# A change to a kernel

A Trainium2 kernel in Tile. Each change is traced through the code before it is run; then its result is given, and at the end why.

## The inputs

From the reference program:

~~~python
kernel_name = 'mk_perceiver_d2_seqx_r4_81c5ff'
~~~

The reference program's inputs, by name, type and shape:

~~~text
x: float32 [16, 64, 256]
ctx_1024: float32 [16, 1601, 256]
mask_BxS2_if0: int32 [16, 1601]
L0_xattn_Wk: float32 [256, 256]
L0_xattn_bk: float32 [256]
L0_xattn_Wv: float32 [256, 256]
L0_xattn_bv: float32 [256]
L0_xattn_Wq: float32 [256, 256]
L0_xattn_bq: float32 [256]
L0_xattn_Woff: float32 [80, 256]
L0_xattn_boff: float32 [80]
L0_xattn_Wo: float32 [256, 256]
L0_xattn_bo: float32 [256]
L0_attn_Wq: float32 [256, 256]
L0_attn_bq: float32 [256]
L0_attn_Wk: float32 [256, 256]
L0_attn_bk: float32 [256]
L0_attn_Wv: float32 [256, 256]
L0_attn_bv: float32 [256]
L0_attn_Wo: float32 [256, 256]
L0_attn_bo: float32 [256]
L0_attn_layerscale: float32 [256]
L0_ffn_router_scale: float32 [256]
L0_ffn_router_w: float32 [256, 8]
L0_ffn_gating_w: float32 [8, 2, 512, 256]
L0_ffn_linear_w: float32 [8, 512, 256]
L0_ffn_per_expert_scale: float32 [8]
L1_xattn_Wq: float32 [256, 1024]
L1_xattn_Wk: float32 [256, 1024]
L1_xattn_Wv: float32 [256, 1024]
L1_xattn_Wk_ip: float32 [256, 1024]
L1_xattn_Wv_ip: float32 [256, 1024]
L1_xattn_Wo: float32 [1024, 256]
L1_xattn_bo: float32 [256]
L1_attn_in_proj_w: float32 [512, 256]
L1_attn_conv_w: float32 [256, 4]
L1_attn_conv_b: float32 [256]
L1_attn_x_proj_w: float32 [33, 256]
L1_attn_A_log: float32 [256, 16]
L1_attn_D_param: float32 [256]
L1_attn_out_proj_w: float32 [256, 256]
L1_ffn_router_w: float32 [32, 256]
L1_ffn_router_bias: float32 [32]
L1_ffn_gate_w: float32 [32, 128, 256]
L1_ffn_up_w: float32 [32, 128, 256]
L1_ffn_down_w: float32 [32, 256, 128]
L1_ffn_sgate_w: float32 [512, 256]
L1_ffn_sup_w: float32 [512, 256]
L1_ffn_sdown_w: float32 [256, 512]
~~~

## The kernel

This version passes the check below. Parts that the changes do not touch are left out, as marked.

~~~python
import math
from contextlib import ExitStack
import concourse.bass as bass
import concourse.tile as tile
from concourse import mybir
from concourse._compat import with_exitstack
from concourse.masks import make_identity
F32 = mybir.dt.float32
I32 = mybir.dt.int32
AF = mybir.ActivationFunctionType
ALU = mybir.AluOpType
AX = mybir.AxisListType
PSUM = bass.MemoryType.PSUM
DRAM = bass.MemoryType.DRAM
P = 128
B, S, D = 16, 64, 256
M = 1601
KC = D // P
# ... lines 19 to 21 left out
HU = 4
APART, AFTER = 16.0, 42.0
RP = 4
E0, HID0, TOP0 = 8, 512, 2
H1, HD1, INNER, TEXT = 16, 64, 1024, 77
IMG = M - TEXT
NHP = H1 // 2
CM = IMG // P
CR = IMG - CM * P
NCH = CM + 1
NB = NCH // 4
NST, NCONV = 16, 4
E1, HID1, TOP1, HS1 = 32, 128, 4, 512
NPAIR = B * S // P
# ... lines 36 to 41 stand in the diff
BIAS_A = [("bkv", 512), ("bq", 256), ("boff", NS), ("bo", 256), ("abqkv", 768), ("abo", 256),
          ("als", 256), ("pes", E0), ("xbo", 256)]
@with_exitstack
def perceiver_kernel(ctx: ExitStack, tc: tile.TileContext, a: dict, out: bass.AP):
    nc = tc.nc
    def mk(pool, shape, tag, dtype=F32, bufs=None):
        return pool.tile(list(shape), dtype, tag=tag, name=tag, bufs=bufs)
    const = ctx.enter_context(tc.tile_pool(name="const", bufs=1))
    small = ctx.enter_context(tc.tile_pool(name="small", bufs=3))
    dram = ctx.enter_context(tc.tile_pool(name="dram", bufs=1, space=DRAM))
    ident = mk(const, [P, P], "ident")
    make_identity(nc, ident)
    x4 = mk(const, [P, NPAIR, D], "x4")
# ... lines 55 to 59 left out
    def mm(o, pairs):
        for i, (l, r) in enumerate(pairs):
            nc.tensor.matmul(o, lhsT=l, rhs=r, start=i == 0, stop=i == len(pairs) - 1)
    def layer_norm(pairs, tag):
        n = len(pairs)
        mv = mk(small, [P, n, 2], f"mv{n}")
        for i, (x, _) in enumerate(pairs):
# ... lines 67 to 74 left out
        for i, (x, o) in enumerate(pairs):
# ... lines 76 to 107 left out
    def bank():
        return mk(pmm, [P, 512], "mm")
# ... lines 110 to 117 left out
    def load(pool, tag, src, shape, bufs=None):
# ... lines 119 to 121 left out
    def normed(tiles, tag, pool):
        xn = mk(pool, [P, len(tiles), D], tag + "n", bufs=1)
        layer_norm([(x4[:, j, :], xn[:, i, :]) for i, j in enumerate(tiles)], tag)
        return xn
    def turned(xn, n, tag, pool):
        xt = mk(pool, [P, KC, n * P], tag + "t", bufs=1)
        for i in range(0, n, 2):
            m = min(2, n - i)
            tp = transposes([xn[:, i + t, k * P : (k + 1) * P] for k in range(KC) for t in range(m)])
            nc.scalar.copy(
                xt[:, :, i * P : (i + m) * P].rearrange("p k (t n) -> p k t n", n=P),
                tp[:, : KC * m, :].rearrange("p (k t) n -> p k t n", t=m),
            )
        return xt
    def biases(pool, tag, names, src):
        at, i0, o = 0, None, {}
# ... lines 138 to 147 left out
        for _ in range(n):
            next(z, None)
    def drain(z):
        for _ in z:
            pass
    def chain(gens):
        for z in gens:
            yield from z() if callable(z) else z
# ... lines 156 to 164 left out
    xw = sx.enter_context(tc.tile_pool(name="xw", bufs=1))
# ... lines 166 to 170 left out
    cvs = {}
    sgp = ExitStack()
    tc.swap_default_side()
    gp = sgp.enter_context(tc.tile_pool(name="gp", bufs=2))
# ... lines 175 to 193 left out
    nc.scalar.dma_start(out=x4, in_=a["x"].rearrange("(t p) d -> p t d", p=P))
# ... lines 195 to 197 left out
    wq = load(sp, "wq", a["wqT"].rearrange(kp, p=P), [P, KC, D], 1)
    woff = load(sp, "woff", a["woffT"].rearrange(kp, p=P), [P, KC, NS], 1)
    bqc = load(sp, "bqc", a["bq"].rearrange("(k p) -> p k", p=P), [P, KC], 1)
    qp = mk(gp, [P, NPAIR, D], "qp", bufs=1)
    wt = mk(gp, [P, NPAIR, NS, 2], "wt", bufs=1)
    ix = mk(gp, [P, NPAIR, NS], "ix", I32, bufs=1)
    qb = mk(gp, [P, NPAIR, H0], "qb", bufs=1)
# ... lines 205 to 208 left out
    for j in range(2):
        r = slice(j * S, (j + 1) * S)
        nc.gpsimd.iota(qi[r].rearrange("p (h k) -> p h k", h=H0), [[0, H0], [1, NK]], base=LEFT, channel_multiplier=1)
        nc.gpsimd.iota(hi[r].rearrange("p (h k) -> p h k", h=H0), [[M, H0], [0, NK]], base=j * M * H0, channel_multiplier=0)
    lt, sgn, la, nla, il, zl = (mk1(NPAIR, n) for n in ("lt", "sgn", "la", "nla", "il", "zl"))
    qref, hbase = mk1(NS, "qref"), mk1(NS, "hbase")
    def lengths():
# ... lines 216 to 225 left out
        pl = bank()
        dge = dg.rearrange("p (j two) -> p two j", two=2)
        for j in range(2):
            nc.tensor.matmul(pl[j * S : (j + 1) * S, :NPAIR], lhsT=ones, rhs=dge[:, j, :], start=True, stop=True)
        nc.vector.tensor_copy(lt, pl[:, :NPAIR])
# ... lines 231 to 234 left out
        nc.vector.reciprocal(il, la)
        nc.vector.tensor_scalar(zl, il, 0.0, None, ALU.mult)
        yield
# ... lines 238 to 244 stand in the diff
            pq = bank()
            mm(pq[:, :D], [(xt[:, k, t * P : (t + 1) * P], wq[:, k, :]) for k in range(KC)])
            nc.vector.tensor_tensor(qp[:, t0 + t, :], pq[:, :D], bias["bq"], ALU.add)
        qt = mk(sp, [P, KC, TOK], "qt", bufs=1)
        for e in range(KC):
            pq = bank()
            mm(pq[:, :TOK], [(wq[:, k, e * P : (e + 1) * P], xt[:, k, :]) for k in range(KC)])
            nc.vector.tensor_scalar(qt[:, e, :], pq[:, :TOK], bqc[:, e : e + 1], None, ALU.add)
# ... lines 253 to 256 left out
        for t in range(TG):
            j = t0 + t
            c = slice(j, j + 1)
            po = bank()
            mm(po[:, :NS], [(qt[:, e, t * P : (t + 1) * P], woff[:, e, :]) for e in range(KC)])
            xs, us = x_[:, t, :], u[:, t, :]
            nc.vector.tensor_tensor(xs, po[:, :NS], bias["boff"], ALU.add)
# ... lines 264 to 281 left out
        wg_ = wt[:, t0 : t0 + TG]
# ... lines 283 to 288 left out
        for t in range(TG):
            j = t0 + t
            nc.vector.tensor_scalar(wt[:, j], wt[:, j], zl[:, j : j + 1], None, ALU.add)
            nc.vector.tensor_tensor(f0[:, t, :], f0[:, t, :], hbase, ALU.add)
        nc.vector.tensor_scalar(ix[:, t0 : t0 + TG, :], f0, float(2 * HD0), None, ALU.mult)
        for t in range(TG):
            y = mk(gp, [P, D], "pr", bufs=1)
            nc.vector.tensor_tensor(
                y.rearrange("p (h d) -> p h d", d=HD0), qp[:, t0 + t, :].rearrange("p (h d) -> p h d", d=HD0),
                bias["bkv"].rearrange("p (h e) -> p h e", h=H0)[:, :, :HD0], ALU.mult,
            )
            nc.vector.tensor_reduce(qb[:, t0 + t, :], y.rearrange("p (h d) -> p h d", d=HD0), AX.X, ALU.add)
        yield
    def keys_values():
        held = kv = None
# ... lines 304 to 319 left out
        for i, (b, m0, r) in enumerate(spans):
            w = min(P, M - m0)
            cx = cxs.pop(i)
# ... lines 323 to 341 left out
    units = [(j, h0) for j in range(NPAIR) for h0 in range(0, H0, HU)]
    gts = {}
    def gather(k):
        i, half = divmod(k, 2)
        j, h0 = units[i]
        if half == 0:
# ... lines 348 to 350 left out
        c0 = h0 * NK + half * n
        ig = mk(gp, [P, n], "ig", I32, bufs=4)
        nc.vector.tensor_copy(ig, ix[:, j, c0 : c0 + n])
        for s in range(n):
            nc.gpsimd.indirect_dma_start(
                out=gf[:, (half * n + s) * 4 * HD0 : (half * n + s + 1) * 4 * HD0],
                out_offset=None,
                in_=tables[j],
                in_offset=bass.IndirectOffsetOnAxis(ap=ig[:, s : s + 1], axis=1),
            )
    def attend(i):
        j, h0 = units[i]
        if j not in cvs:
            cvs[j] = mk(const, [P, D], "cv", bufs=4)
        cv = cvs[j]
        n = HU * NK
        hs = slice(h0, h0 + HU)
        gt = gts.pop(i)
        w = wt[:, j, h0 * NK : h0 * NK + n, :].rearrange("p (h k) c -> p h (k c)", k=NK)
# ... lines 370 to 373 left out
        s2 = mk(gp, [P, HU, 2 * NK], "s2")
        nc.vector.tensor_reduce(s2, pr, AX.X, ALU.add)
        nc.vector.tensor_tensor(s2, s2, qb[:, j, hs].unsqueeze(2).to_broadcast([P, HU, 2 * NK]), ALU.add)
        nc.vector.tensor_tensor(s2, s2, w, ALU.mult)
        sc = mk(gp, [P, HU, NK], "sc")
        nc.vector.tensor_reduce(sc, s2.rearrange("p h (k c) -> p h k c", c=2), AX.X, ALU.add)
# ... lines 380 to 388 left out
        nc.vector.tensor_tensor(
            s2.rearrange("p h (k c) -> p h k c", c=2),
# ... lines 391 to 394 left out
        nc.vector.tensor_tensor(pr, gt[:, :, :, HD0:], s2.unsqueeze(3).to_broadcast(sh), ALU.mult)
        c4 = cv[:, h0 * HD0 : (h0 + HU) * HD0].rearrange("p (h d) -> p h d", d=HD0)
        nc.vector.tensor_reduce(c4, pr.rearrange("p h j d -> p h d j"), AX.X, ALU.add)
        nc.vector.tensor_reduce(mx, s2, AX.X, ALU.add)
# ... lines 399 to 405 left out
    def texts(tp_):
        rows = B * TEXT
        nt = (rows + P - 1) // P
        txs = [mk(tp_, [P, 4, D], "vtw", bufs=3) for _ in range(0, nt, 4)]
        for b in range(B):
            r = b * TEXT
            while r < (b + 1) * TEXT:
# ... lines 413 to 428 left out
        for c in range(nt):
# ... lines 430 to 435 left out
        for q in range(B // 4):
            for hp in range(NHP):
                if hp % 4 == 0:
                    kt = mk(tp_, [P, 4, n4], "kts", bufs=2)
                pk = bank()
                mm(pk[:, :n4], [(wkt[:, k, hp * P : (hp + 1) * P], tt[:, k, q * n4 : (q + 1) * n4]) for k in range(KC)])
                nc.scalar.copy(kt[:, hp % 4, :], pk[:, :n4])
                if hp % 4 == 3:
                    for i in range(4):
                        nc.sync.dma_start(out=ktd[q * 4 + i, :, hp - 3 : hp + 1, :], in_=kt[:, :, i * TEXT : (i + 1) * TEXT])
                if hp % 2:
                    yield
        for c in range(nt):
            w = min(P, rows - c * P)
            v = mk(tp_, [P, INNER], "vtw", bufs=3)
            for h in range(2):
                pv = bank()
                mm(pv[:w], [(tt[:, k, c * P : c * P + w], wvt[:, k, h * 512 : (h + 1) * 512]) for k in range(KC)])
                nc.scalar.copy(v[:w, h * 512 : (h + 1) * 512], pv[:w])
            nc.sync.dma_start(out=vtd[c * P : c * P + w, :], in_=v[:w])
# ... lines 456 to 462 stand in the diff
        def __init__(self, pool, nt, ne, top):
            self.pool, self.nt, self.ne, self.top = pool, nt, ne, top
            self.nb = blocks_of(nt, ne, top)
            self.rank, self.mask, self.gate = (mk(pool, [P, nt, ne], t, bufs=1) for t in ("rank", "mask", "gate"))
# ... lines 467 to 470 left out
            self.col, self.tok = mk(pool, [P, P], "col", I32, bufs=1), mk(pool, [P, nt], "tok", I32, bufs=1)
            nc.gpsimd.iota(self.col, [[1, P]], base=0, channel_multiplier=0)
            nc.gpsimd.iota(self.tok, [[P, nt]], base=0, channel_multiplier=1)
        def number(self, j):
            ne = self.ne
            nc.vector.tensor_tensor_scan(self.rank[:, j, :], self.on[:, :ne], self.mask[:, j, :], 0.0, ALU.mult, ALU.add)
            nc.vector.tensor_tensor(self.rank[:, j, :], self.rank[:, j, :], self.mask[:, j, :], ALU.mult)
        def floor(self, y):
# ... lines 479 to 481 left out
            nc.vector.tensor_copy(yf, yi)
            nc.vector.tensor_tensor(y, yf, y, ALU.is_gt)
# ... lines 484 to 493 stand in the diff
            nc.vector.tensor_copy(pos.rearrange("p t e -> p (t e)"), pc)
            run_ = mk(rp, [P, nt + 1, ne], "run", bufs=1)
            nc.vector.tensor_scalar(run_[:, 0, :], on[:, :ne], 0.0, None, ALU.mult)
            for t in range(nt):
                nc.vector.tensor_tensor(run_[:, t + 1, :], pt_[:, t * ne : (t + 1) * ne], run_[:, t, :], ALU.add)
            nc.vector.tensor_tensor(pos, pos, run_[:, :nt, :], ALU.add)
            yield
            own, end, base = (mk(rp, [P, ne], t, bufs=1) for t in ("nb", "end", "base"))
            nc.vector.tensor_scalar(own, run_[:, nt, :], float(P - 1), 1.0 / P, ALU.add, ALU.mult)
            self.floor(own)
            nc.vector.tensor_tensor_scan(end, on[:, :ne], own, 0.0, ALU.mult, ALU.add)
            nc.vector.tensor_tensor(base, end, own, ALU.subtract)
            nc.vector.scalar_tensor_tensor(pos, base.unsqueeze(1).to_broadcast(sh), float(P), pos, ALU.mult, ALU.add)
            sl, bk, self.w = (mk(rp, [P, top, nt], t, bufs=1) for t in ("slf", "bk", "gk"))
            tmp = mk(rp, sh, "tmp", bufs=1)
            for k in range(top):
# ... lines 510 to 512 left out
            tk, cf = mk(rp, [P, nt], "tokf", bufs=1), mk(rp, [P, P], "colf", bufs=1)
            nc.vector.tensor_copy(tk, self.tok)
            nc.vector.tensor_copy(cf, self.col)
            nc.vector.tensor_scalar(end, end, tk[:, :1], None, ALU.is_le)
            ev = mk(rp, [P, 1], "ev", bufs=1)
            nc.vector.tensor_reduce(ev, end, AX.X, ALU.add)
            nc.vector.tensor_scalar(ev, ev, float(ne - 1), None, ALU.min)
            yield
            pe = bank()
            nc.tensor.matmul(pe[:1, :nb], lhsT=ev[:nb], rhs=ident[:nb, :nb], start=True, stop=True)
            self.slot = mk(rp, [P, top, nt], "sli", I32, bufs=1)
            nc.vector.tensor_copy(self.slot, sl)
            nc.vector.tensor_scalar(bk, sl, 1.0 / P, None, ALU.mult)
            self.floor(bk)
            nc.vector.scalar_tensor_tensor(sl, bk, -float(P), sl, ALU.mult, ALU.add)
            self.expert = mk(rp, [1, nb], "evr", I32, bufs=1)
# ... lines 529 to 545 stand in the diff
            for k in range(top):
                nc.vector.scalar_tensor_tensor(tmp, self.rank, float(k + 1), self.gate, ALU.is_equal, ALU.mult)
                nc.vector.tensor_reduce(self.w[:, k, :].unsqueeze(2), tmp, AX.X, ALU.add)
    def combine(ep, tb, t0, yd, done, ahead=5):
        jobs = [(t, k) for t in range(tb.nt) for k in range(tb.top)]
        ys = {}
        def fetch(i):
            if i < len(jobs):
                t, k = jobs[i]
                y = ys[i] = mk(ep, [P, D], "yk", bufs=ahead + 1)
                nc.gpsimd.indirect_dma_start(
                    out=y, out_offset=None, in_=yd,
                    in_offset=bass.IndirectOffsetOnAxis(ap=tb.slot[:, k, t : t + 1], axis=0),
                )
        for i in range(ahead):
            fetch(i)
        yield
        for i, (t, k) in enumerate(jobs):
            fetch(i + ahead)
            xs = x4[:, t0 + t, :]
            nc.vector.scalar_tensor_tensor(xs, ys.pop(i), tb.w[:, k, t : t + 1], xs, ALU.mult, ALU.add)
# ... lines 567 to 575 stand in the diff
        wo = wload(a["woT"].rearrange(kp, p=P), [P, KC, D])
# ... lines 577 to 590 stand in the diff
            nc.vector.tensor_tensor(xs, xs, bs["bo"], ALU.add)
# ... lines 592 to 618 stand in the diff
                r = slice(j * S, (j + 1) * S)
                sg = mk(lp, [P, S], "sg")
                nc.vector.tensor_scalar(sg[r], ps[r, r], 1.0 / math.sqrt(D), -math.log(S), ALU.mult, ALU.add)
# ... lines 622 to 628 stand in the diff
                    pv[:, e * P : (e + 1) * P],
                    lhsT=qkv[:, t, 2 * D + e * P : 2 * D + (e + 1) * P],
                    rhs=att[t], start=True, stop=True,
                )
            ot = mk(lp, [P, KC, P], "ct")
# ... lines 634 to 662 stand in the diff
            nc.vector.tensor_scalar(l, pr[:, :E0], ss[:, t : t + 1], 1.0 / math.sqrt(D), ALU.mult, ALU.mult)
            p = softmax_rows(l, E0, "0")
# ... lines 665 to 671 stand in the diff
            nc.vector.tensor_tensor(c, p, m, ALU.mult)
            rn = mk(lp, [P, 1], "rn")
            rz = mk(lp, [P, 1], "rz")
# ... lines 675 to 679 left out
            yield
        if tb is not None:
            return
# ... lines 683 to 709 stand in the diff
            held = (e, act, lin)
        second(*held)
        yield
    def gelus(lp, tb):
        nh = HID0 // 2
        xs, st = {}, {}
        def fetch(i):
            if i >= tb.nb:
                return
            if i % 4 == 0:
                m = min(4, tb.nb - i)
                st["ev"] = mk(lp, [1, 4], "ev4", I32, bufs=2)
                nc.vector.tensor_copy(st["ev"][:, :m], tb.expert[:, i : i + m])
            x = mk(lp, [P, D], "xb", bufs=2)
            nc.gpsimd.indirect_dma_start(
                out=x, out_offset=None, in_=x0d, in_offset=bass.IndirectOffsetOnAxis(ap=tb.row[:, i : i + 1], axis=0)
            )
            v = nc.sync.value_load(st["ev"][0:1, i % 4 : i % 4 + 1], min_val=0, max_val=E0 - 1)
            w = []
            for hf in range(2):
                w.append(load(lp, "w", a["gate0"][bass.ds(v, 1), hf].rearrange("o (k p) i h -> p (o k) i h", p=P), [P, KC, 2, nh], 5))
            w.append(load(lp, "w", a["lin0"][bass.ds(v, 1)].rearrange("o (c p) d -> p (o c) d", p=P), [P, HID0 // P, D], 5))
            xs[i] = (x, w)
        def turn(i):
            if i < tb.nb:
                x, w = xs.pop(i)
                tp = transposes([x[:, k * P : (k + 1) * P] for k in range(KC)])
                xt = mk(lp, [P, KC, P], "xbt", bufs=2)
                nc.scalar.copy(xt, tp[:, :KC, :])
                st[i] = (xt, w)
        def second(i, act, lin):
            po = bank()
            mm(po[:, :D], [(act[:, c, :], lin[:, c, :]) for c in range(HID0 // P)])
            y = mk(lp, [P, D], "yb", bufs=2)
            nc.scalar.copy(y, po[:, :D])
            nc.scalar.dma_start(out=y0d[i * P : (i + 1) * P, :], in_=y)
        fetch(0)
        fetch(1)
        yield
        turn(0)
        held = None
        for i in range(tb.nb):
            xt, w = st.pop(i)
            act = mk(lp, [P, HID0 // P, P], "bact", bufs=2)
            for hf in range(2):
                ph = bank().rearrange("p (c i n) -> p c i n", c=2, i=2)
                for c in range(2):
                    for h in range(2):
                        mm(ph[:, c, h, :], [(w[hf][:, k, h, c * P : (c + 1) * P], xt[:, k, :]) for k in range(KC)])
# ... lines 759 to 763 left out
                gl = mk(lp, [P, 2, P], "gl")
                nc.scalar.activation(gl, ph[:, :, 0, :], AF.Gelu_apprx_tanh)
                nc.vector.tensor_tensor(act[:, 2 * hf : 2 * hf + 2, :], gl, ph[:, :, 1, :], ALU.mult)
# ... lines 767 to 771 left out
    class Cross:
        def __init__(self, xc):
# ... lines 774 to 777 left out
            self.xn, self.pe = {}, {}
# ... lines 779 to 787 left out
        def text_loads(self, b):
            if b >= B:
                return
            self.kt[b] = load(self.xp, "kt", ktd[b], [P, NHP, TEXT], 1)
# ... lines 792 to 796 left out
        def turn(self, b):
# ... lines 798 to 800 left out
            ct = self.ctx[b] = mk(self.xc, [P, KC, NCH * P], "cT", bufs=1)
# ... lines 802 to 813 left out
        def queries(self, t, part):
# ... lines 815 to 820 left out
            else:
                xt = self.xn.pop(t)
# ... lines 823 to 848 left out
        def text_turn(self, b, h):
            if b >= B:
                return
            if h == 0:
                self.ptt[b] = mk(self.xp, [P, NHP, P], "ptt", bufs=2)
            pe = self.pe.pop((b, h))
            tp = transposes([pe[:, i, :] for i in range(4)], TEXT)
            nc.scalar.copy(self.ptt[b][:TEXT, h * 4 : h * 4 + 4, :], tp[:TEXT])
        def fold(self, n):
            if n >= B * NHP:
                return
            b, hp = divmod(n, NHP)
            w = self.w[b, hp // 4]
            rhs = qbds[b // 2 % 2][:, hp, b % 2].rearrange("p h q -> p (h q)")
            pf = bank()
            for k in range(KC):
                nc.tensor.matmul(pf[:, k * P : (k + 1) * P], lhsT=w[:, hp % 4, k * P : (k + 1) * P], rhs=rhs,
# ... lines 866 to 868 left out
        def out(self, n):
            if n < 0:
                return
            b, hp = divmod(n, NHP)
            t, bb = divmod(b, 2)
            if t not in self.yt:
                self.yt[t] = mk(self.xp, [P, NHP, 2, S], "yt", bufs=2)
            ot = self.ot.pop(n)
            py = bank()
            for h in range(2):
                r = slice(h * HD1, (h + 1) * HD1)
                cols = slice(hp * P + h * HD1, hp * P + (h + 1) * HD1)
                mm(py[r, :S], [(self.vt[b][:TEXT, cols], self.ptt[b][:TEXT, hp, r])]
                   + [(wvi[:, k, cols], ot[:, k, r]) for k in range(KC)])
            nc.scalar.copy(self.yt[t][:, hp, bb, :], py[:, :S])
        def project(self, t):
            if t < 0:
                return
            yt = self.yt.pop(t)
            po = bank()
            for q4 in range(2):
                w = load(xw, "wq", a["xwo"][q4 * 512 : (q4 + 1) * 512, :].rearrange("(c p) d -> p c d", p=P), [P, 4, D], 2)
                for c in range(4):
                    nc.tensor.matmul(
                        po[:, :D], lhsT=yt[:, q4 * 4 + c].rearrange("p b q -> p (b q)"), rhs=w[:, c, :],
                        start=q4 + c == 0, stop=q4 * 4 + c == NHP - 1,
                    )
            xs = x4[:, t, :]
            nc.vector.tensor_tensor(xs, xs, xbo, ALU.add)
            nc.vector.tensor_tensor(xs, po[:, :D], xs, ALU.add)
        def product(self, n, part, po):
            b = n // NHP
            pt, cn = pts[n % 2], self.cn[b]
            for c in range(part * 4, part * 4 + 4):
                w = P if c < CM else CR
                nc.tensor.matmul(po, lhsT=pt[:w, c, :], rhs=cn[:w, c, :], start=c == 0, stop=c == NCH - 1)
        def turn_out(self, n):
            if n < 0:
                return
            os_ = self.os.pop(n)
# ... lines 909 to 915 stand in the diff
            last = B * NHP
            live = n < last
            old = 0 <= n - 1 < last
            if live:
                ct, qf = self.ctx[b], self.qf.pop(n)
                mp_ = mk(self.xp, [P, NB, P], "mp", bufs=1)
                st = []
            for i in range(NB):
                if live:
                    s = big().rearrange("p (c n) -> p c n", n=P)
                    for c in range(4):
                        j = (i * 4 + c) * P
                        mm(s[:, c, :], [(ct[:, k, j : j + P], qf[:, k, :]) for k in range(KC)])
                    st.append(s)
                if live:
                    nc.vector.tensor_reduce(mp_[:, i, :], s.rearrange("p c n -> p n c"), AX.X, ALU.max)
                    if i:
# ... lines 933 to 938 stand in the diff
                self.out(n - 2)
            if hp == NHP - 1:
                self.turn(b + 1)
            if old:
                po = bank()[:, : D + 1]
                self.product(n - 1, 0, po)
            if live:
                tm = bank()
# ... lines 947 to 949 left out
            if mid is not None:
                next(mid, None)
            tick(4.3)
            if old:
                self.product(n - 1, 1, po)
            if live:
                mb = bank()
# ... lines 957 to 961 left out
            if live:
# ... lines 963 to 967 left out
                    nc.vector.tensor_tensor(o, st[i][:, :m, :], mc.to_broadcast([P, m, P]), ALU.subtract)
                    nc.scalar.activation(o, o, AF.Exp)
# ... lines 970 to 975 stand in the diff
                nc.vector.reciprocal(rc, po[:, D:])
                os_ = self.os[n - 1] = mk(self.xp, [P, D], "os", bufs=1)
                nc.vector.tensor_scalar(os_, po[:, :D], rc, None, ALU.mult)
            if hp == 0:
                self.weights(b, 1)
                self.text_loads(b + 1)
            if hp == 1 and b >= 1:
                self.loads(b + 1)
            if hp == 4:
                self.weights(b + 1, 0)
            if bb == 1 and hp in (0, 1, 2):
                self.queries(t + 1, hp)
            if hp == 3:
                self.text(b + 1, 0)
            elif hp == 4:
                self.text(b + 1, 1)
                self.text_turn(b + 1, 0)
            elif hp == 5:
                self.text_turn(b + 1, 1)
            if bb == 0 and hp == 2:
                self.project(t - 1)
            if side is not None:
                next(side, None)
            tick(4.3)
# ... lines 1000 to 1020 left out
    NS2 = TOK // S
    rows_d = [mk(dram, [NR, TOK], f"rows{g}") for g in range(NG)]
    class Ssm:
        def __init__(self, mp):
# ... lines 1025 to 1028 left out
            self.cw = load(mp, "cw", a["mconv"].rearrange(kp, p=P), [P, KC, NCONV])
# ... lines 1030 to 1036 left out
        def group(self, g, wide=None):
            mp, w_in, w_xp, w_out, cw, cb, dp, al = (
                self.mp, self.w_in, self.w_xp, self.w_out, self.cw, self.cb, self.dp, self.al)
            tiles = range(g * TG, (g + 1) * TG)
            sh = [P, KC, TOK]
            xn = normed(tiles, "m", mp)
            yield
            xt = turned(xn, TG, "m", mp)
# ... lines 1045 to 1112 left out
            for n in range(NST):
                i = n - n % 2
                pb, pc = bc[i]
# ... lines 1116 to 1132 left out
            for t in range(TG):
                po = bank()
# ... lines 1135 to 1141 left out
    class Route:
# ... lines 1143 to 1148 left out
        def scores(self, xt, t, mask, gate):
            rp = self.rp
# ... lines 1151 to 1173 left out
        def group(self, g):
            xn = normed(range(g * TG, (g + 1) * TG), "m", self.mp)
            nc.sync.dma_start(out=xnd[g * TOK : (g + 1) * TOK, :].rearrange("(t p) d -> p t d", p=P), in_=xn)
            yield
            xt = self.xt[:, :, g * TOK : (g + 1) * TOK]
# ... lines 1179 to 1186 left out
    def sparse(ep, tb):
        AHEAD = 5
        xb, yb = {}, {}
# ... lines 1190 to 1207 left out
        def turn(i):
# ... lines 1209 to 1212 left out
            xt = mk(ep, [P, KC, P], "xbt", bufs=3)
            nc.scalar.copy(xt, tp[:, :KC, :])
            st[i] = (xt, wg, wd)
        def hidden(i):
            xt, wg, wd = st.pop(i)
            ph = big()[:, : 2 * P].rearrange("p (i n) -> p i n", i=2)
# ... lines 1219 to 1224 left out
        def down(i):
# ... lines 1226 to 1228 left out
            po = bank()
# ... lines 1230 to 1262 left out
    def dense(tiles, ep, xt, experts, side, gw=None, routers=(), after=None, lead=0):
        nt, t0 = len(tiles), tiles[0]
# ... lines 1265 to 1268 left out
        def second(e, act, wd):
            for i in range(0, nt, 2):
                po = bank().rearrange("p (t d) -> p t d", t=2)
                for t in range(2):
                    mm(po[:, t, :], [(act[:, (i + t) * P : (i + t + 1) * P], wd)])
                if e < 0:
                    xs = x4[:, t0 + i : t0 + i + 2, :]
                    nc.vector.tensor_tensor(xs, po, xs, ALU.add)
                else:
                    for t in range(2):
                        xs = x4[:, t0 + i + t, :]
                        nc.vector.scalar_tensor_tensor(xs, po[:, t, :], gw[:, i + t, e : e + 1], xs, ALU.mult, ALU.add)
        held = None
        for e in experts:
            wg, wd = have.pop(e) if e in have else experts_part(ep, e)
            act = mk(ep, [P, nn], f"act{nt}", bufs=3)
            for c0 in range(0, nn, 384):
                cw = min(384, nn - c0)
                pg, pu = big()[:, :cw], big()[:, :cw]
                mm(pg, [(wg[:, k, 0, :], xt[:, k, c0 : c0 + cw]) for k in range(KC)])
                mm(pu, [(wg[:, k, 1, :], xt[:, k, c0 : c0 + cw]) for k in range(KC)])
                if held and c0 == 0:
                    second(*held)
                sl = mk(ep, [P, cw], f"sl{nt}", bufs=2)
                swiglu(act[:, c0 : c0 + cw], sl, pg, pu)
                if routers:
                    next(routers[0], None)
                next(side, None)
            if routers:
                drain(routers.pop(0))
            held = (e, act, wd)
            if after is not None and e == experts[1]:
                next(after)
        second(*held)
    attends = chain([(lambda i=i: attend(i)) for i in range(len(units))])
    pace = {"now": 0.0, "open": False, "gather": 0.0, "k": 0, "sub": 0, "due": {}}
    def attended():
        return pace["sub"] // 2
    def tick(us):
        pace["now"] += us
        now = pace["now"]
        k = pace["k"]
        if pace["open"] and now >= pace["gather"] and k < 2 * len(units) and k // 2 < attended() + 4:
            gather(k)
            pace["due"][k // 2] = now + AFTER
            pace["k"] = k + 1
            pace["gather"] = now + APART
        i = attended()
        if i < len(units) and pace["k"] > 2 * i + 1 and now >= pace["due"][i]:
            next(attends)
            pace["sub"] += 1
    ET = mybir.EngineType
    with tc.manual_schedule(engines={ET.PE, ET.DVE, ET.Activation}):
# ... lines 1322 to 1324 left out
            nc.gpsimd.memset(z[:, CM, :], 0.0)
        nc.sync.dma_start(out=rsc, in_=a["rscale"].rearrange("(k p) -> p k", p=P))
        nc.sync.dma_start(out=rws, in_=a["router0"].rearrange(kp, p=P))
# ... lines 1328 to 1335 stand in the diff
                run(early)
            if s == 14:
                pace["open"] = True
            tick(3.9)
            if s >= 18 and next(text, True) is None:
                tick(2.4)
            if s == 60:
                drain(text)
                stx.close()
                tc.swap_default_side()
                slp = ExitStack()
                lp = slp.enter_context(tc.tile_pool(name="lp", bufs=2))
# ... lines 1348 to 1371 stand in the diff
        while attended() < len(units):
            cr.step()
        sgp.close()
        tc.swap_default_side()
        slp = ExitStack()
# ... lines 1377 to 1387 stand in the diff
        sm_ = ExitStack()
        rp = sm_.enter_context(tc.tile_pool(name="rp", bufs=1))
        mp = sm_.enter_context(tc.tile_pool(name="mp", bufs=1))
        tc.swap_default_side()
        ssm = Ssm(mp)
        rt = Route(rp, mp)
        for g in range(NG - 1):
            side = chain([ssm.begin] * (g == 0) + [ssm.group(g), rt.group(g)] + [rt.tb.slots] * (g == NG - 2))
            while cr.n < 32 * g + 35:
                cr.step()
            while side.gi_frame and cr.n < B * NHP + 3:
                cr.step(side if g or cr.n % 2 else None, side)
            drain(side)
        while cr.n < B * NHP + 3:
            cr.step()
        sx.close()
        ep = ctx.enter_context(tc.tile_pool(name="ep", bufs=1))
        first, last = range(NTA), range(NTA, NPAIR)
        blocks = sparse(ep, rt.tb)
        side = ssm.group(NG - 1, ep)
        dense(first, ep, rt.xt, range(-(HS1 // P), 0), side, after=blocks, lead=4)
        i = 0
        for _ in blocks:
            i += 1
            if i % 2:
                next(side, None)
        drain(side)
        xn = normed(last, "g", ep)
        xt = turned(xn, NPAIR - NTA, "g", ep)
        gw = mk(ep, [P, NPAIR - NTA, E1], "gw")
        mask = mk(ep, [P, E1], "mkl")
        routers = [rt.scores(xt, t, mask, gw[:, t, :]) for t in range(NPAIR - NTA)]
        def store(t):
            if t % 2:
                nc.sync.dma_start(
                    out=out[(t - 1) * P : (t + 1) * P, :].rearrange("(t p) d -> p t d", p=P), in_=x4[:, t - 1 : t + 1, :]
                )
        side = combine(ep, rt.tb, 0, ygd, store)
        dense(last, ep, xt, range(-(HS1 // P), E1), side, gw, routers)
        drain(side)
        nc.sync.dma_start(
            out=out[NTA * P :, :].rearrange("(t p) d -> p t d", p=P), in_=x4[:, NTA:, :]
# ... lines 1430 to 1502 left out
~~~

## The check

Each version is built for the chip and then run in the instruction-level simulator with its race detector on. The run must end, and the outputs must be finite and agree with the reference within bounds. A version can fail by a data race, a semaphore race, a deadlock, NaN or inf, wrong values, a read of memory that it has not written, or a refusal by the build. The simulator fills memory that was never written with NaN and refuses most reads of bytes that still belong to an earlier tile. Tile gives a tile its slot at its first write; tiles of one tag take their slots in the order in which the code first writes them, while other ready work may be reordered; a deadlock over slots is found when the kernel is built.

## Change 1, to the kernel above

~~~diff
--- before.py
+++ after.py
@@ -36,6 +36,7 @@
 NG = 4
 TG = NPAIR // NG
 TOK = TG * P
+ND0 = 3
 NTA = NPAIR - TG
 NBA = (NTA * P * TOP1 + E1 * (P - 1)) // P
 LN_EPS = 1e-5
@@ -238,7 +239,8 @@
     def samples(g):
         t0 = g * TG
         xn = normed(range(t0, t0 + TG), "s", sp)
-        yield
+        for _ in range(4 if g else 2):
+            yield
         xt = turned(xn, TG, "s", sp)
         yield
         for t in range(TG):
@@ -456,7 +458,7 @@
             yield
     def blocks_of(nt, ne, top):
         return (nt * P * top + ne * (P - 1)) // P
-    NT0 = NPAIR // 2
+    NT0 = NPAIR - ND0
     x0d, y0d = mk(dram, [NT0 * P, D], "x0d"), mk(dram, [blocks_of(NT0, E0, TOP0) * P, D], "y0d")
     xnd, ygd = mk(dram, [NTA * P, D], "xnd"), mk(dram, [blocks_of(NTA, E1, TOP1) * P, D], "ygd")
     class Table:
@@ -484,10 +486,9 @@
             nc.vector.tensor_tensor(y, yf, y, ALU.subtract)
         def slots(self):
             rp, on, nt, ne, nb, top = self.pool, self.on, self.nt, self.ne, self.nb, self.top
-            n = nt * ne
             sh = [P, nt, ne]
             mf = self.mask.rearrange("p t e -> p (t e)")
-            pc, pt_ = bank()[:, :n], bank()[:, :n]
+            pc, pt_ = bank()[:, : nt * ne], bank()[:, : nt * ne]
             nc.tensor.matmul(pc, lhsT=self.up, rhs=mf, start=True, stop=True)
             nc.tensor.matmul(pt_, lhsT=on, rhs=mf, start=True, stop=True)
             pos = mk(rp, sh, "pos", bufs=1)
@@ -529,17 +530,18 @@
             nc.vector.tensor_copy(self.expert, pe[:1, :nb])
             yield
             po = bank()[:, :nb]
-            half = nt // 2
-            s1, s2 = [P, half, P], [P, half, nb]
-            for q in range(2 * top):
-                k, t = q // 2, slice(q % 2 * half, (q % 2 + 1) * half)
-                hp, hb = mk(rp, s1, "hp", bufs=1), mk(rp, s2, "hb", bufs=1)
+            w = 2 if nt % 3 else 3
+            parts = [(k, t, min(w, nt - t)) for k in range(top) for t in range(0, nt, w)]
+            for q, (k, t, n) in enumerate(parts):
+                s1, s2, t = [P, n, P], [P, n, nb], slice(t, t + n)
+                hp, hb = mk(rp, [P, w, P], "hp", bufs=1)[:, :n], mk(rp, [P, w, nb], "hb", bufs=1)[:, :n]
                 nc.vector.tensor_tensor(hp, cf.unsqueeze(1).to_broadcast(s1), sl[:, k, t].unsqueeze(2).to_broadcast(s1), ALU.is_equal)
                 nc.vector.tensor_tensor(hb, cf[:, :nb].unsqueeze(1).to_broadcast(s2), bk[:, k, t].unsqueeze(2).to_broadcast(s2), ALU.is_equal)
                 nc.vector.tensor_tensor(hb, hb, tk[:, t].unsqueeze(2).to_broadcast(s2), ALU.mult)
                 yield
-                for i in range(half):
-                    nc.tensor.matmul(po, lhsT=hp[:, i, :], rhs=hb[:, i, :], start=q + i == 0, stop=q + i == 2 * top + half - 2)
+                for i in range(n):
+                    nc.tensor.matmul(po, lhsT=hp[:, i, :], rhs=hb[:, i, :], start=q + i == 0,
+                                     stop=q + 1 == len(parts) and i + 1 == n)
             self.row = mk(rp, [P, nb], "row", I32, bufs=1)
             nc.vector.tensor_copy(self.row, po)
             yield
@@ -567,9 +569,10 @@
             if k + 1 == tb.top:
                 done(t)
             yield
-    def middle(g, lp, tb=None):
-        tiles = range(g * TG, (g + 1) * TG)
-        xg = x4[:, g * TG : (g + 1) * TG, :]
+    def middle(t0, nt, lp, tb=None):
+        tiles = range(t0, t0 + nt)
+        tok = nt * P
+        xg = x4[:, t0 : t0 + nt, :]
         def wload(src, shape):
             return load(lp, "w", src, shape, 4 if tb is None else 5)
         bs = biases(lp, "lbias", ("bo", "abqkv", "abo", "als", "pes"), a["bias_a"])
@@ -577,14 +580,14 @@
         aw2 = [wload(a["awqkvT"].rearrange(kp, p=P)[:, :, c0 : c0 + n], [P, KC, n]) for c0, n in ((0, 2 * D), (2 * D, D))]
         awo = wload(a["awoT"].rearrange(kp, p=P), [P, KC, D])
         cts = []
-        for t in range(TG):
-            cv = cvs.pop(g * TG + t)
+        for t in range(nt):
+            cv = cvs.pop(t0 + t)
             tp = transposes([cv[:, k * P : (k + 1) * P] for k in range(KC)])
             ct = mk(lp, [P, KC, P], "ct")
             nc.scalar.copy(ct, tp[:, :KC, :])
             cts.append(ct)
         yield
-        for t in range(TG):
+        for t in range(nt):
             po = bank()
             mm(po[:, :D], [(cts[t][:, k, :], wo[:, k, :]) for k in range(KC)])
             xs = xg[:, t, :]
@@ -592,27 +595,27 @@
             nc.vector.tensor_tensor(xs, po[:, :D], xs, ALU.add)
         xn = normed(tiles, "x", lp)
         yield
-        xt = turned(xn, TG, "x", lp)
-        yield
-        qkv = mk(lp, [P, TG, 3 * D], "qkv", bufs=1)
-        for t in range(TG):
+        xt = turned(xn, nt, "x", lp)
+        yield
+        qkv = mk(lp, [P, nt, 3 * D], "qkv", bufs=1)
+        for t in range(nt):
             cols = slice(t * P, (t + 1) * P)
             for i, (c0, n) in enumerate(((0, 2 * D), (2 * D, D))):
                 pq = bank()
                 mm(pq[:, :n], [(xt[:, k, cols], aw2[i][:, k, :]) for k in range(KC)])
                 nc.vector.tensor_tensor(qkv[:, t, c0 : c0 + n], pq[:, :n], bs["abqkv"][:, c0 : c0 + n], ALU.add)
             yield
-        qk = [qkv[:, t, i * D : (i + 1) * D] for t in range(TG) for i in range(2)]
+        qk = [qkv[:, t, i * D : (i + 1) * D] for t in range(nt) for i in range(2)]
         layer_norm([(x, x) for x in qk], "qk")
         yield
         qkts = []
-        for t in range(TG):
+        for t in range(nt):
             tp = transposes([qk[2 * t + i][:, k * P : (k + 1) * P] for i in range(2) for k in range(KC)])
             qkt = mk(lp, [P, 4, P], "qkt")
             nc.scalar.copy(qkt, tp)
             qkts.append(qkt)
         yield
-        for t in range(TG):
+        for t in range(nt):
             ps = bank()
             mm(ps[:, :P], [(qkts[t][:, 2 + k, :], qkts[t][:, k, :]) for k in range(KC)])
             for j in range(2):
@@ -622,7 +625,7 @@
                 nc.scalar.activation(att[t][r, r], sg[r], AF.Sigmoid)
         yield
         ots = []
-        for t in range(TG):
+        for t in range(nt):
             pv = bank()
             for e in range(KC):
                 nc.tensor.matmul(
@@ -634,29 +637,30 @@
             nc.scalar.copy(ot.rearrange("p k n -> p (k n)"), pv[:, : KC * P])
             ots.append(ot)
         yield
-        for t in range(TG):
+        for t in range(nt):
             pp = bank()
             mm(pp[:, :D], [(ots[t][:, e, :], awo[:, e, :]) for e in range(KC)])
             y = mk(lp, [P, D], "y")
             nc.vector.tensor_tensor(y, pp[:, :D], bs["abo"], ALU.add)
             nc.vector.tensor_tensor(y, y, bs["als"], ALU.mult)
             nc.vector.tensor_tensor(xg[:, t, :], xg[:, t, :], y, ALU.add)
+        yield
         xn = normed(tiles, "x", lp)
         if tb is not None:
-            q0 = (tiles[0] - NT0) * P
-            nc.sync.dma_start(out=x0d[q0 : q0 + TOK, :].rearrange("(t p) d -> p t d", p=P), in_=xn)
-        yield
-        xt = turned(xn, TG, "x", lp)
-        ss = mk(lp, [P, TG], "ss")
-        for t in range(TG):
+            q0 = (t0 - ND0) * P
+            nc.sync.dma_start(out=x0d[q0 : q0 + tok, :].rearrange("(t p) d -> p t d", p=P), in_=xn)
+        yield
+        xt = turned(xn, nt, "x", lp)
+        ss = mk(lp, [P, nt], "ss")
+        for t in range(nt):
             y = mk(lp, [P, D], "y")
             nc.scalar.activation(y, xn[:, t, :], AF.Square, accum_out=ss[:, t : t + 1])
         nc.vector.tensor_scalar(ss, ss, 1.0 / D, 1e-6, ALU.mult, ALU.add)
         nc.scalar.activation(ss, ss, AF.Sqrt)
         nc.vector.reciprocal(ss, ss)
         yield
-        cw = mk(lp, [P, TG, E0], "cw")
-        for t in range(TG):
+        cw = mk(lp, [P, nt, E0], "cw")
+        for t in range(nt):
             pr = bank()
             mm(pr[:, :E0], [(xt[:, k, t * P : (t + 1) * P], rws[:, k, :]) for k in range(KC)])
             l = mk(lp, [P, E0], "lg")
@@ -665,7 +669,7 @@
             m = ranks(lp, l, E0, tri0, TOP0, "0")
             c = cw[:, t, :]
             if tb is not None:
-                j = tiles[t] - NT0
+                j = tiles[t] - ND0
                 c = tb.gate[:, j, :]
                 nc.vector.tensor_copy(tb.mask[:, j, :], m)
                 tb.number(j)
@@ -683,27 +687,27 @@
         nh = HID0 // 2
         held = None
         def second(e, act, lin):
-            po = bank().rearrange("p (t d) -> p t d", t=TG)
-            for t in range(TG):
+            po = bank()[:, : nt * D].rearrange("p (t d) -> p t d", t=nt)
+            for t in range(nt):
                 mm(po[:, t, :], [(act[:, c, t * P : (t + 1) * P], lin[:, c, :]) for c in range(HID0 // P)])
                 nc.vector.scalar_tensor_tensor(
                     xg[:, t, :], po[:, t, :], cw[:, t, e : e + 1], xg[:, t, :], ALU.mult, ALU.add
                 )
         for e in range(E0):
-            act = mk(lp, [P, HID0 // P, TOK], "act")
+            act = mk(lp, [P, HID0 // P, tok], "act")
             lin = None
             for hf in range(2):
                 wg = wload(a["gate0"][e, hf].rearrange("(k p) i h -> p k i h", p=P), [P, KC, 2, nh])
                 if hf:
                     lin = wload(a["lin0"][e].rearrange("(c p) d -> p c d", p=P), [P, HID0 // P, D])
                 for c in range(nh // P):
-                    ph = bank().rearrange("p (i n) -> p i n", i=2)
+                    ph = bank()[:, : 2 * tok].rearrange("p (i n) -> p i n", i=2)
                     for i in range(2):
                         mm(ph[:, i, :], [(wg[:, k, i, c * P : (c + 1) * P], xt[:, k, :]) for k in range(KC)])
                     if held and hf * 2 + c == 1:
                         second(*held)
                         held = None
-                    gl = mk(lp, [P, TOK], "gl")
+                    gl = mk(lp, [P, tok], "gl")
                     nc.scalar.activation(gl, ph[:, 0, :], AF.Gelu_apprx_tanh)
                     nc.vector.tensor_tensor(act[:, hf * 2 + c, :], gl, ph[:, 1, :], ALU.mult)
                     yield
@@ -909,7 +913,7 @@
             tp = transposes([os_[:, k * P : (k + 1) * P] for k in range(KC)])
             ot = self.ot[n] = mk(self.xp, [P, KC, P], "ot", bufs=2)
             nc.scalar.copy(ot, tp[:, :KC, :])
-        def step(self, side=None, mid=None):
+        def step(self, side=None, mid=None, more=None, late=None):
             n = self.n
             b, hp = divmod(n, NHP)
             t, bb = divmod(b, 2)
@@ -933,6 +937,8 @@
                         nc.vector.tensor_tensor(mp_[:, 0, :], mp_[:, 0, :], mp_[:, i, :], ALU.max)
                 if i == 1 and n - 2 < last:
                     self.turn_out(n - 2)
+                if i == 1 and more is not None:
+                    next(more, None)
                 if i == 0:
                     tick(4.3)
             if n - 2 < last:
@@ -970,6 +976,8 @@
                 o = pt[:CR, CM, :]
                 nc.vector.tensor_tensor(o, st[-1][:CR, 3, :], mc[:CR, 0, :], ALU.subtract)
                 nc.scalar.activation(o, o, AF.Exp)
+            if late is not None:
+                next(late, None)
             if old:
                 self.product(n - 1, 2, po)
                 rc = mk(small, [P, 1], "xrc")
@@ -1328,8 +1336,19 @@
         xbo = biases(const, "xbo", ("xbo",), a["bias_a"])["xbo"]
         kv = keys_values()
         early = chain([lengths()] + [samples(g) for g in range(NG)])
-        lp = mids = None
+        lp = None
+        mids = [lambda: middle(0, TG, lp), lambda: middle(TG, ND0 - TG, lp)]
+        need = [TG * 4, ND0 * 4]
         text = texts(tpp)
+        def mid():
+            if mids and attended() >= need[0]:
+                if callable(mids[0]):
+                    mids[0] = mids[0]()
+                if next(mids[0], True) is None:
+                    tick(2.4)
+                else:
+                    mids.pop(0)
+                    need.pop(0)
         for s in range(B * 7 + 1):
             run(kv)
             if s >= 1:
@@ -1348,24 +1367,18 @@
                 tc.swap_default_side()
                 for k in range(KC):
                     nc.vector.tensor_scalar(rws[:, k, :], rws[:, k, :], rsc[:, k : k + 1], None, ALU.mult)
-            if lp and attended() >= 8:
-                mids = mids or middle(0, lp)
-                if next(mids, True) is None:
-                    tick(2.4)
+            if lp:
+                mid()
         drain(kv)
         skv.close()
-        while attended() < 8:
-            tick(2.4)
-        for _ in mids or middle(0, lp):
-            tick(2.4)
-        while attended() < 16:
-            tick(2.4)
         wvi = load(xw, "wvi", a["xwvi"].rearrange(kp, p=P), [P, KC, INNER])
         xc = sx.enter_context(tc.tile_pool(name="xc", bufs=1))
         cr = Cross(xc)
         cr.loads(0)
-        for _ in middle(1, lp):
-            tick(2.4)
+        while mids:
+            if attended() < need[0]:
+                tick(2.4)
+            mid()
         slp.close()
         xp = sx.enter_context(tc.tile_pool(name="xp", bufs=1))
         drain(cr.begin(xp))
@@ -1377,11 +1390,10 @@
         lp = slp.enter_context(tc.tile_pool(name="lp2", bufs=2))
         tc.swap_default_side()
         tb0 = Table(lp, NT0, E0, TOP0)
-        side = chain([middle(NG // 2, lp, tb0), middle(NG // 2 + 1, lp, tb0), tb0.slots, lambda: gelus(lp, tb0), lambda: combine(lp, tb0, NT0, y0d, lambda t: None, 1)])
-        while cr.n < 4 * 16 - 8:
-            cr.step(side, side)
-            for _ in range(1 + cr.n % 2):
-                next(side, None)
+        side = chain([middle(t0, min(TG, NPAIR - t0), lp, tb0) for t0 in range(ND0, NPAIR, TG)]
+                     + [tb0.slots, lambda: gelus(lp, tb0), lambda: combine(lp, tb0, ND0, y0d, lambda t: None, 1)])
+        while side.gi_frame and cr.n < NHP * 2 * ND0 - 8:
+            cr.step(side, side, side, side)
         drain(side)
         slp.close()
         tc.swap_default_side()
~~~

### Trace

1. The diff in order.
- `ND0 = 3` is new.
- `samples` idles 4 or 2 yields before `turned` (tag "st").
- `NT0` becomes `NPAIR - ND0`, which resizes x0d, y0d and the `Table` tiles.
- `slots` only inlines `nt * ne`. Its one-hot loop uses `parts`, with tags "hp" and "hb" at width `w` and one PSUM group `po`.
- `middle(t0, nt, lp, tb)` replaces `middle(g, ...)`. It touches the tags xn, xt, qkv, ss, cw, act and gl, the PSUM views in `second` and `ph`, the `cvs.pop(t0 + t)` reads, and one more yield.
- `step` takes `more` and `late`.
- The driver has `mids`, `need` and `mid()`; tiles 0-1 and tile 2 are handled early.
- The later `side` chain covers tiles 3..7, and its loop bound changes.

2. Constants. `NPAIR` = 16*64/128 = 8, `TG` = 2, `TOK` = 256. `NT0` goes from 4 to 5. For table 0, `blocks_of(5, 8, 2)` = (1280 + 1016)//128 = 17, where it was 2040//128 = 15. x0d has 640 rows and y0d 2176.

3. Samples. The added yields delay `turned`, which reads `xn`, and the work after it. Its tile "sn" has `bufs=1`, and the next group's `normed` is issued after this generator has finished with it. `early` is a chain, so no group overlaps another. How often `run` advances it is in a left-out line. The printed lines show no misordered pair here.

4. Do the `slots` parts cover every tile and close the PSUM group once? For nt = 5, 5 % 3 = 2, so w = 2. Per k the parts are (0,2), (2,2), (4,1), giving 6 in all. The first matmul has q+i = 0 and starts the group. At q = 1, i = 0 start is False. The last part is q = 5, n = 1, i = 0, and stop is True. For nt = 6 w is 3, with 8 parts, and the end is q = 7, i = 2. The slice `[:, :n]` of hp and hb is fully written before its matmuls. Coverage is complete.

5. `middle` shapes. With nt = 2, `second` views 512 columns and `ph` is 2*256 = 512, one bank each. With nt = 1 they are 256 columns each. `mm` on `ph[:, i, :]` writes 128 columns from an `xt` of 128. The "act" tile becomes [P, 4, 128]. In `turned`, n = 1 gives m = 1 and two transposes; the copy reads `tp[:, :2]`. Nothing runs outside its tile.

6. DRAM rows and table indices. The chain gives t0 = 3, 5, 7 with nt = 2, 2, 1. `q0` is 0, 256, 512, and the last write ends at 640, equal to x0d's rows. `j = tiles[t] - ND0` runs 0..4, inside 5. `combine(..., ND0, ...)` adds to x4 tiles 3..7. These agree.

7. Is tile 3 ready when the cross attention asks for it? The loop bound is 8*2*3 - 8 = 40. `queries(t + 1, hp)` with t = 2, bb = 1, hp = 0 is step n = 40. `drain(side)` runs first, so tile 3's x4 has been updated in program order, and the Tile dependencies follow that order.

8. Early `mids`. `need` is [8, 12]. The old driver waited for 8 attended units for tiles 0-1 and 16 for tiles 2-3, so a tile has 4 units. Tile 2 is complete at 12. `callable(mids[0])` is true for the lambda and false for the generator, and the pop follows exhaustion. Each gate fits its tiles.

9. Next, who holds `cv`. `attend` allocates `cvs[j] = mk(const, [P, D], "cv", bufs=4)` and writes it through the reduce into `c4`. No diff hunk touches this line, so there are four slots. The sole printed consumer is `cvs.pop(t0 + t)` in `middle`, whose transposes read cv on PE. A slot is free only after those reads.

10. Old count: tiles 0-1 were consumed by `middle(0)` and tiles 2-3 by `middle(1)`, both before the loop `while attended() < len(units): cr.step()`. That loop finished tiles 4, 5, 6, 7: exactly four live buffers.

11. New count: the early middles consume tiles 0, 1 and 2. `slp.close()`, `cr.begin` and then the same `while attended() < len(units): cr.step()` follow. That loop leaves only when all 32 units, tiles 3..7 included, have been attended. `side`, which holds the middles for tiles 3..7, is built after it, behind `sgp.close()`. Live without a consumer by then: cv3, cv4, cv5, cv6, cv7, which is five tiles over four slots.

12. Could some slot come free anyway? Tiles 0, 1, 2 free three slots, which go to later tiles; cv3 has the other. With cv3, cv4, cv5, cv6 held, cv7's first write (unit 28, the reduce into `c4` on VectorE) needs a release. The earliest release is cv3's, after the transposes of `middle(3, 2, lp, tb0)`. Those are written after the whole attend loop.

13. Can PE run those transposes ahead? The block is `tc.manual_schedule(engines={ET.PE, ET.DVE, ET.Activation})`, so PE keeps the written order. Before them PE has matmuls of `cr.step` that need VectorE results, such as queries, maxima and `os_`. VectorE is stopped at cv7's write, as the Trainium skill's PSUM page makes its queue strict FIFO. Even unit 28 itself cannot finish, and the remaining attends, steps and middles stand behind it on VectorE. The wait is circular: cv7's write waits for the cv3 read, which stands behind work needing VectorE past cv7's write.

14. `more` and `late`. `cr.step(side, side, side, side)` advances one generator at four points. `turn_out` precedes `more`, and `late` precedes `product(n - 1, 2, po)`, with `po` still open across it. Whether the bank ring tolerates a `bank()` taken in between rests on the left-out pool size. This lies after the cycle in program order.

15. Weighing. The index and bank arithmetic hold. The cv tag is one buffer short on every schedule, since the order is fixed and no pace value changes that tiles 3..7 are all attended before any of their middles. The forecast is that slot allocation finds a cycle at build time, ahead of anything numeric.

Verdict before the run: it deadlocks (chance of passing: 4 in 100).

### Result

The version deadlocked.

~~~text
DeadlockException: Deadlock detected!
Tile cn_10048 (needed by I-10049, InstMemset from kernel.py::787) is waiting for a slot of tag 'cn' (without tag= or offset=, a tile's tag is its name) of pool 'xc' (bufs=2); all of that tag's slots are held by cn_7928, cn_8986.
Tile vt_9929 (needed by I-9930, InstDMACopy from kernel.py::797) is waiting for a slot of tag 'vt' (without tag= or offset=, a tile's tag is its name) of pool 'xp' (bufs=2); all of that tag's slots are held by vt_7809, vt_8856.
Tile wk_9925 (needed by I-9926, InstDMACopy from kernel.py::121) is waiting for a slot of tag 'wk' (without tag= or offset=, a tile's tag is its name) of pool 'xw' (bufs=2); all of that tag's slots are held by wk_8852, wk_9374.
Tile wq_12871 (needed by I-12872, InstDMACopy from kernel.py::121) is waiting for a slot of tag 'wq' (without tag= or offset=, a tile's tag is its name) of pool 'xw' (bufs=2); all of that tag's slots are held by wq_10170, wq_10176.
Tile kt_12638 (needed by I-12639, InstDMACopy from kernel.py::121) is waiting for a slot of tag 'kt' (without tag= or offset=, a tile's tag is its name) of pool 'xp' (bufs=1); all of that tag's slots are held by kt_9927.
Tile cv_9483 (needed by I-9537, InstTensorReduce from kernel.py::399) is waiting for a slot of tag 'cv' (without tag= or offset=, a tile's tag is its name) of pool 'const' (bufs=4); all of that tag's slots are held by cv_4235, cv_5268, cv_6636, cv_8064.
If the tiles on a line above must be live at the same time, raise bufs= for their tag or give some of them another tag.
  line 1511, in kernel: with _tile.TileContext(nc) as tc:
~~~

## Why change 1 failed

Another version passed the same check. Against the failing version:

~~~diff
--- before.py
+++ after.py
@@ -363,7 +363,7 @@
     def attend(i):
         j, h0 = units[i]
         if j not in cvs:
-            cvs[j] = mk(const, [P, D], "cv", bufs=4)
+            cvs[j] = mk(const, [P, D], "cv", bufs=NPAIR - ND0)
         cv = cvs[j]
         n = HU * NK
         hs = slice(h0, h0 + HU)
@@ -738,13 +738,13 @@
             if i < tb.nb:
                 x, w = xs.pop(i)
                 tp = transposes([x[:, k * P : (k + 1) * P] for k in range(KC)])
-                xt = mk(lp, [P, KC, P], "xbt", bufs=2)
+                xt = mk(lp, [P, KC, P], "ct")
                 nc.scalar.copy(xt, tp[:, :KC, :])
                 st[i] = (xt, w)
         def second(i, act, lin):
             po = bank()
             mm(po[:, :D], [(act[:, c, :], lin[:, c, :]) for c in range(HID0 // P)])
-            y = mk(lp, [P, D], "yb", bufs=2)
+            y = mk(lp, [P, D], "y")
             nc.scalar.copy(y, po[:, :D])
             nc.scalar.dma_start(out=y0d[i * P : (i + 1) * P, :], in_=y)
         fetch(0)
~~~

Tag "cv" has four buffers (`bufs=4`), and the only printed reader that frees one is `cvs.pop(t0 + t)` in `middle`. After the change the early `mids` take only tiles 0, 1 and 2 (`middle(0, TG, lp)`, `middle(TG, ND0 - TG, lp)`). Then `while attended() < len(units): cr.step()` attends all units, and the chain of `middle` for tiles 3 to 7 is built after that loop. So 8 - 3 = 5 cv tiles must be live at once.

The message shows this: `cv_9483`, needed by I-9537, an InstTensorReduce, waits while `cv_4235`, `cv_5268`, `cv_6636` and `cv_8064` hold all four slots. They are likely tiles 7 and 3 to 6. The first transposes that would free tile 3 are written later, and `manual_schedule` lists PE, DVE and Activation. The lines for cn, vt, wk, wq and kt are likely cross work stuck behind that write.

In the kernel before the change `middle(1, lp)` read tiles 2 and 3 before the loop, which left exactly four.

`bufs=NPAIR - ND0` gives five and cures it. Putting "xbt" and "yb" on "ct" and "y" likely only saves space. The deciding rule, one slot per live tile of a tag, comes from the message.

On a chip. The build stops while the instructions are being ordered, so no program exists and nothing reaches a chip.

The trace in hindsight. The forecast was right, and by the real cause. Steps 9 to 13 decided it: four live tiles before, five after, with unit 28 (7 * 4) as the blocked first write, matching the InstTensorReduce in the message. Recounting 17 blocks, 640 and 2176 rows, the bound 40 and `need` of 8 and 12 gives the same values. For VectorE, step 13 leaned on the chip's queue order, whereas the build stops earlier, and the written order that `manual_schedule` likely keeps for DVE as for PE is what closes the cycle. Steps 3 and 14 rested on left-out lines (`run`, the PSUM pool). The passing version keeps the `more` and `late` calls of step 14, so that doubt did not fail its check.

To carry over. When a change moves work that consumes a tag's tiles to after the loop that produces them, count how many tiles of that tag are written before the first remaining consumer and compare with `bufs`, mainly where the engines keep the written order.
